# A change to a kernel

A Trainium2 kernel in raw Bass. Each change is traced through the code before it is run; then its result is given, and at the end why.

## The inputs

From the reference program:

~~~python
kernel_name = 'mk_macaron_d1_jaxref_r8_8325b7'
~~~

The reference program's inputs, by name, type and shape:

~~~text
L0_attn_x: float32 [32, 256, 128]
L0_attn_A_log: float32 [128, 16]
L0_attn_B_param: float32 [128, 16]
L0_attn_C_param: float32 [128, 16]
L0_attn_log_dt: float32 [128]
L0_attn_in_w: float32 [256, 128]
L0_attn_in_b: float32 [256]
L0_attn_out_w: float32 [128, 128]
L0_attn_out_b: float32 [128]
L0_attn_ln_g: float32 [128]
L0_attn_ln_b: float32 [128]
L0_ffn_gamma_x: float32 [128]
L0_ffn_gamma_slot: float32 [128]
L0_ffn_slot_embeds: float32 [8, 64, 128]
L0_ffn_w1: float32 [128, 512]
L0_ffn_w2: float32 [512, 128]
~~~

## The kernel

This version passes the check below. Parts that the changes do not touch are left out, as marked.

~~~python
import math
from contextlib import ExitStack
import concourse.bass as bass
from concourse import mybir
F32 = mybir.dt.float32
F32R = mybir.dt.float32r
F16 = mybir.dt.float16
BF16 = mybir.dt.bfloat16
ALU = mybir.AluOpType
ACT = mybir.ActivationFunctionType
AX = mybir.AxisListType.X
P = 128
LN_EPS = 1e-5
RMS_EPS = 1e-12
LOG_A_MIN = math.log(1e-8)
DT_MIN, DT_MAX = 1e-4, 1.0
CLIP = 10.0
HALF = 4096.0
WIDE = 32768.0
SHIFT = math.log(HALF)
ROUND = 2.0 ** -8
def macaron_kernel(nc, x_in, A_log, B_param, C_param, log_dt, in_w, in_b, out_w, out_b,
                   ln_g, ln_b, gamma_x, gamma_slot, slot_embeds, w1, w2, out):
    NB, SEQ, D = x_in.shape
    TT = SEQ // P
    NT = NB * TT
    NS = A_log.shape[1]
    SLOTS = slot_embeds.shape[0] * slot_embeds.shape[1]
    ST = SLOTS // P
    HID = w1.shape[1]
    HT = HID // P
    assert D == P and TT == 2 and ST == 4 and HT == 4 and NB % 2 == 0
    CH = 8
    NCH = D // CH
    RING = 10
    BANKS = 8
    EARLY = 5
    LAG0 = SEQ // 2 - 1
    KP = 384
    XCH = 8
    XB = NB // XCH
    x_dram = x_in.rearrange("b (h p) d -> p (b h) d", p=P)
    out_dram = out.rearrange("b (h p) d -> p (b h) d", p=P)
    resp_dram = nc.dram_tensor("resp_dram", [D, 2, KP], F16, kind="Internal")
    ctx = ExitStack()
    with ctx:
        def sb(name, shape, dt=F32, where=ctx):
            return where.enter_context(nc.sbuf_tensor(name, shape, dt))
        def psum(name, shape):
            return ctx.enter_context(nc.psum_tensor(name, shape, F32))
        def sem(name):
            return ctx.enter_context(nc.semaphore(name))
# ... lines 53 to 70 left out
        new_mv = sb("new_mv", [P, TT, 2])
        mix_var = sb("mix_var", [P, 2, 2, TT])
        mix_scale = sb("mix_scale", [P, 2, TT])
        res2 = sb("res2", [P, TT, D])
        nmean = sb("nmean", [P, NT])
        rstd = sb("rstd", [P, NT])
        mhalf = sb("mhalf", [P, ST])
        bn6 = sb("bn6", [P, 2, 6])
        bnm = sb("bnm", [P, 2, 6])
# ... lines 80 to 94 left out
        ncm = sb("ncm", [P, 2, ST], F32)
        rowmax = sb("rowmax", [P, TT], F32)
        nrowmax = sb("nrowmax", [P, TT], F32)
        rowsum = sb("rowsum", [P, 2, TT], F32)
        rrow = sb("rrow", [P, TT], F32)
# ... lines 100 to 178 left out
        LT = bankT[:, :, :].rearrange("p a (s t) -> p (a s) t", t=SEQ)
        SC = 130
# ... lines 181 to 191 left out
        inT_s = sem("inT_s")
        bias_s, ones_s, rstd_s, EcTh_s, proch_s = (sem(n) for n in ("bias_s", "ones_s", "rstd_s", "EcTh_s", "proch_s"))
        n2_s, nrm_s, in_row, inT_ps, mix_set = (sem(n) for n in ("n2_s", "nrm_s", "in_row", "inT_ps", "mix_set"))
        ssm_exp, logA_s, powers_s, cbs_s = (sem(n) for n in ("ssm_exp", "logA_s", "powers_s", "cbs_s"))
# ... lines 196 to 199 left out
        mbn_s, mag_s, mvar_s = (sem(n) for n in ("mbn_s", "mag_s", "mvar_s"))
        xn_s, xT_ps, xTh_s, xT_s = (sem(n) for n in ("xn_s", "xT_ps", "xTh_s", "xT_s"))
        LT_ps, L_ps, Ld_ps = (sem(n) for n in ("LT_ps", "L_ps", "Ld_ps"))
        cmax_s, ncmax_s, rmax_s, nrmax_s = (sem(n) for n in ("cmax_s", "ncmax_s", "rmax_s", "nrmax_s"))
        Ec_s, EcT_ps, EcT_s = (sem(n) for n in ("Ec_s", "EcT_ps", "EcT_s"))
        Ed_s = [sem(f"Ed{t}_s") for t in range(TT)]
# ... lines 206 to 221 left out
        def steps(eng, body, first, loop_from, loop_to, last):
            for i in range(first, loop_from):
                body(i, i % 2, lambda k, i=i: 0 <= i + k < NB)
            with eng.Fori(0, (loop_to - loop_from) // 2, 1) as j:
                for p in range(2):
                    body(j * 2 + (loop_from + p), (loop_from + p) % 2, lambda k: True)
            for i in range(loop_to, last + 1):
                body(i, i % 2, lambda k, i=i: 0 <= i + k < NB)
        def h_bank(k):
            return (bankH[:, 0, :], bankH[:, 1, :], bankM[:, 0, :], bankH[:, 0, :])[k]
        def i_is(i, n):
            return type(i) is int and i == n
        def tile(t, n=1):
            return x[:, bass.ds(t, n), :]
        FFN1 = dict(first=-3, loop_from=3, loop_to=NB - 3, last=NB + 2)
        FFN2 = dict(first=-4, loop_from=2, loop_to=NB - 4, last=NB - 1)
        def split3(eng, out_ap, ah, al, bh, bl, stop=True, start=True):
            eng.matmul(out_ap, ah, bh, start=start, stop=False)
            eng.matmul(out_ap, ah, bl, start=False, stop=False)
            return eng.matmul(out_ap, al, bh, start=False, stop=stop)
        def toep_slot(s):
            return toep_early[:, s, :, :, :] if s < EARLY else toep_late[:, s - EARLY, :, :, :]
        def toeplitz(s, c, part, lag):
            return toep_slot(s)[:, c, part, lag:lag + P]
        def u_part(part, b):
            v = u[:, :, part, :].rearrange("p c (h b) -> p h c b", h=2)
            return v[:, :, :, bass.ds(b, 1)].rearrange("p h c o -> p h (c o)")
        u32 = u[:, :, :, :].rearrange("p c s n -> p (c s n)").bitcast(F32).rearrange("p (c n) -> p c n", n=2 * NB)
        def y_of(c, n):
            return u32[:, bass.ds(c, n), :]
        def conv_bank(g):
            b = (bankH, bankM, bankL, bankT)[g % BANKS // 2]
            return b[:, g % 2, :].rearrange("p (c n) -> p c n", n=2 * NB)
        def conv_chunks(chunk):
            for g in range(NCH):
                chunk(g, g % RING)
        @block.sync
        def _(sp):
# ... lines 260 to 283 left out
            for c in range(NCH):
# ... lines 285 to 287 left out
                if c >= RING:
                    sp.wait_ge(conv_ps, c - RING + 1)
                for part in range(2):
                    src = bass.AP(resp_dram, c * CH * 2 * KP + part * KP,
                                  [[1, P], [2 * KP, CH], [1, SEQ]])
                    sp.dma_start(toep_slot(s)[:, :, part, :], src).then_inc(toep_s[s], 16)
            with sp.Fori(0, NB // 2, 1) as j:
                sp.wait_ge(x_s, j * 2 + (NB + 2))
                sp.dma_start(out_dram[:, bass.ds(j * 4, 4), :], x[:, bass.ds(j * 4, 4), :]).then_inc(stored, 16)
            sp.wait_ge(stored, 16 * (NB // 2))
        @block.gpsimd
        def _(pool):
            pool.memset(ident[:, :], 0.0).then_inc(consts, 1)
            pool.memset(identb[:, :], 0.0).then_inc(consts, 1)
            pool.memset(flip[:, :], 0.0).then_inc(consts, 1)
            pool.wait_ge(consts, 3)
            for m in (ident, identb):
                pool.affine_select(out=m[:, :], in_=m[:, :], compare_op=ALU.not_equal, fill=1.0, base=0,
                                   pattern=[[-1, P]], channel_multiplier=1).then_inc(consts, 1)
            pool.affine_select(out=flip[:, :], in_=flip[:, :], compare_op=ALU.not_equal, fill=1.0, base=1 - P,
                               pattern=[[1, P]], channel_multiplier=1).then_inc(consts, 1)
            pool.iota(lags[:, :], pattern=[[1, SEQ]], base=0, channel_multiplier=0,
                      allow_small_or_imprecise_dtypes=True).then_inc(consts, 1)
            pool.memset(mhalf[:, :], -0.5).then_inc(consts, 1)
            pool.memset(half[:, :], 0.5).then_inc(consts, 1)
            pool.memset(mone[:, :], -1.0).then_inc(consts, 1)
            pool.memset(zero[:, :], 0.0).then_inc(consts, 1)
            pool.wait_ge(consts, 11)
            count = [0]
            def link(ins):
                count[0] += 1
                ins.then_inc(pool_seq, 1)
                pool.wait_ge(pool_seq, count[0])
            pool.wait_ge(se_floor, 1)
            pool.tensor_tensor(sef[:, :], ms[:, :], mhalf[:, :], ALU.pow).then_inc(se_scale, 1)
            def decay():
                pool.wait_ge(ssm_exp, 2)
                link(pool.tensor_scalar(dt[:, :], expdt[:, :], DT_MIN, DT_MAX, ALU.max, ALU.min))
                link(pool.tensor_scalar(logA[:, :], expA[:, :], dt[:, 0:1], -1.0, ALU.mult, ALU.mult))
                pool.tensor_scalar(logA[:, :], logA[:, :], LOG_A_MIN, 0.0, ALU.max, ALU.min).then_inc(logA_s, 1)
            def gains():
                link(pool.tensor_tensor(cb[:, :], Bp[:, :], Cp[:, :], ALU.mult))
                link(pool.tensor_scalar(cb[:, :], cb[:, :], dt[:, 0:1], None, ALU.mult))
                link(pool.tensor_tensor(cbn[:, :], cb[:, :], cb[:, :], ALU.mult))
                link(pool.tensor_tensor(cbn[:, :], cbn[:, :], half[:, :], ALU.pow))
                n = NS // 2
                while n:
                    link(pool.tensor_tensor(cbn[:, 0:n], cbn[:, 0:n], cbn[:, n:2 * n], ALU.add))
                    n //= 2
                link(pool.tensor_scalar(cbs[:, :], cbn[:, 0:1], 1e-18, 1.01 / HALF, ALU.max, ALU.mult))
                link(pool.tensor_tensor(rcbs[:, :], cbs[:, :], mone[:, :], ALU.pow))
                pool.tensor_scalar(cb[:, :], cb[:, :], rcbs[:, 0:1], None, ALU.mult).then_inc(cbs_s, 1)
                pool.wait_ge(cbs_s, 1)
            def response(q):
                n = NS // 4
                pool.wait_ge(powers_s, (q + 1) * n)
                mine = powers[:, q * n:(q + 1) * n, :]
                link(pool.tensor_tensor(mine, mine, cb[:, q * n:(q + 1) * n].unsqueeze(2).to_broadcast([P, n, SEQ]),
                                        ALU.mult))
                while n > 1:
                    n //= 2
                    link(pool.tensor_tensor(mine[:, 0:n, :], mine[:, 0:n, :], mine[:, n:2 * n, :], ALU.add))
                if q > 0:
                    so_far = powers[:, 0, :] if q == 1 else resp[:, :]
                    link(pool.tensor_tensor(resp[:, :], so_far, mine[:, 0, :], ALU.add))
            def response_parts():
                pool.memset(respp[:, :, 0:LAG0], 0.0).then_inc(resp_s, 1)
                pool.memset(respp[:, :, LAG0 + SEQ:KP], 0.0).then_inc(resp_s, 1)
                pool.tensor_copy(respp[:, 0, LAG0:LAG0 + SEQ], resp[:, :]).then_inc(resp_s, 1)
                pool.wait_ge(resp_s, 3)
                pool.tensor_tensor(respp[:, 1, LAG0:LAG0 + SEQ], resp[:, :], respp[:, 0, LAG0:LAG0 + SEQ],
                                   ALU.subtract).then_inc(resp_s, 1)
            def centred(dst, b, done, value):
                t = b * TT
                pool.tensor_tensor(dst, tile(t, TT), nmean[:, bass.ds(t, TT)].unsqueeze(2).to_broadcast([P, TT, D]),
                                   ALU.add).then_inc(done, 1)
                pool.wait_ge(done, value)
            def ffn_scale(base, i, par, has):
                if has(3):
                    pool.wait_ge(var_s, i + (base + 4))
                    pool.tensor_tensor(scale_x[:, 1 - par, :], floor_var[:, 1 - par, :], mhalf[:, 0:TT], ALU.pow)\
                        .then_inc(scale_s, 1)
            def xn_parts(base, i, par, has):
                if has(2):
                    pool.wait_ge(xn_s, i + (base + 3))
                    if has(0):
                        pool.wait_ge(slots_ps, i + (base + 1))
                    pool.tensor_tensor(xnh[:, par, :, 0:D], xn[:, par, :, :],
                                       zero[:, :].unsqueeze(2).to_broadcast([P, TT, D]), ALU.add).then_inc(xnh_s, 1)
                    pool.wait_ge(xnh_s, i + (base + 3))
                    pool.tensor_tensor(xnl[:, par, :, :], xn[:, par, :, :], xnh[:, par, :, 0:D], ALU.subtract)\
                        .then_inc(xnp_s, 1)
            def body1(i, par, has):
                if has(-2):
                    pool.wait_ge(mscale_s, i - 1)
                    if has(-3):
                        pool.wait_ge(mT_ps, i - 2)
                    centred(xc[:, :, :], i - 2, xc_s, i - 1)
                    pool.tensor_tensor(xm[:, :, :], xc[:, :, :], mix_scale[:, par, :].unsqueeze(2).to_broadcast([P, TT, D]),
                                       ALU.mult).then_inc(xm_s, 1)
                xn_parts(0, i, par, has)
                if i_is(i, 0):
                    pool.wait_ge(n2_s, 1)
                    pool.tensor_tensor(nrm[:, :], n2[:, :], mhalf[:, 0:1], ALU.pow).then_inc(nrm_s, 1)
                ffn_scale(0, i, par, has)
                if i_is(i, -3):
                    decay()
                if has(-1):
                    pool.wait_ge(mvar_s, 2 * i)
                    pool.tensor_tensor(mix_scale[:, 1 - par, :], mix_var[:, 0, 1 - par, :], mhalf[:, 0:TT],
                                       ALU.pow).then_inc(mscale_s, 1)
                    pool.tensor_tensor(rstd[:, bass.ds((i - 1) * TT, TT)], mix_var[:, 1, 1 - par, :], mhalf[:, 0:TT],
                                       ALU.pow).then_inc(rstd_s, 1)
                if i_is(i, -2):
                    gains()
                if i_is(i, -1):
                    pool.wait_ge(b2_s, 1)
                    pool.tensor_tensor(rb[:, :], b2[:, :], mhalf[:, 0:1], ALU.pow).then_inc(rb_s, 1)
                if i_is(i, 0):
                    for q in range(3):
                        response(q)
                if i_is(i, 1):
                    response(3)
                if i_is(i, 2):
                    response_parts()
            def residual(i, has):
                c = i + 4
                if has(3):
                    pool.wait_ge(upd_s, c)
                centred(res[:, :, :], c, rc_s, i + 5)
                pool.tensor_tensor(res2[:, :, :], res[:, :, :],
                                   rstd[:, bass.ds(c * TT, TT)].unsqueeze(2).to_broadcast([P, TT, D]),
                                   ALU.mult).then_inc(res_s, 1)
                pool.wait_ge(res_s, i + 5)
                pool.tensor_tensor(resb[:, :, :], res2[:, :, :], obias[:, :].unsqueeze(1).to_broadcast([P, TT, D]),
                                   ALU.add).then_inc(resb_s, 1)
            def body2(i, par, has):
                if i_is(i, -4):
                    residual(i, has)
                    pool.wait_ge(z_s, NB)
                    pool.wait_ge(y_s, NCH + BANKS)
                if has(4):
                    if has(3):
                        pool.wait_ge(ygT_ps, i + 4)
                    y = u32[:, :, :].rearrange("p c (h b) -> p h c b", h=2)[:, :, :, bass.ds(i + 4, 1)]
                    pool.tensor_tensor(yg[:, :, :], y.rearrange("p h c o -> p h (c o)"),
                                       z[:, :, bass.ds(i + 4, 1), :].rearrange("p h o c -> p h (o c)"),
                                       ALU.mult).then_inc(yg_s, 1)
                    if not i_is(i, -4):
                        residual(i, has)
                xn_parts(NB, i, par, has)
                ffn_scale(NB, i, par, has)
            steps(pool, body1, **FFN1)
            pool.wait_ge(mT_ps, NB)
            pool.wait_ge(rstd_s, NB)
            steps(pool, body2, **FFN2)
        @block.scalar
        def _(act):
            act.dma_start(gslot[:, :], gamma_slot.partition_broadcast(P)).then_inc(w_g, 16)
            act.dma_start(gxrow[:, :], gamma_x.partition_broadcast(P)).then_inc(w_g, 16)
            act.dma_start(gxcol[:, :], gamma_x.rearrange("(d o) -> d o", o=1)).then_inc(w_w1, 16)
            act.wait_ge(w_se, 16)
            for s in range(ST):
                e = act.activation(sq[:, s, :], raw_se[:, s, :], ACT.Square, accum_out=ss[:, s:s + 1])
            e.then_inc(se_sum, 1)
            act.wait_ge(w_ssm, 64)
            act.activation(expA[:, :], Alog[:, :], ACT.Exp).then_inc(ssm_exp, 1)
            act.activation(expdt[:, :], ldt[:, :], ACT.Exp).then_inc(ssm_exp, 1)
            act.wait_ge(w_w1, 32)
            act.activation(w1h[:, :], raw_w1[:, :], ACT.Copy, scale=gxcol[:, 0:1]).then_inc(w1h_s, 1)
            act.activation(w1sq[:, :], raw_w1[:, :], ACT.Square, scale=gxcol[:, 0:1], accum_out=w1sum[:, :])\
               .then_inc(wsum_s, 1)
            act.wait_ge(w_w2, 16)
            act.activation(w2sq[:, :, :], raw_w2[:, :, :], ACT.Square).then_inc(wsum_s, 1)
            act.wait_ge(logA_s, 1)
            act.wait_ge(consts, 7)
            for n in range(NS):
                act.activation(powers[:, n, :], lags[:, :], ACT.Exp, scale=logA[:, n:n + 1]).then_inc(powers_s, 1)
            def second_half(base, i):
                act.wait_ge(sT_ps, i + (base + 1))
                act.activation(sTh[:, :], bankM[:, 0, :], ACT.Copy).then_inc(sTh_s, 1)
                for k in range(HT):
                    act.wait_ge(h_ps[k], i + (base + 1))
                    act.activation(hT[:, k, :], h_bank(k), ACT.Gelu).then_inc(gelu_s[k], 1)
            def combine_weights(base, i, nxt):
                act.wait_ge(nrmax_s, i + (base + 2))
                for t in range(TT):
                    e = act.activation(E_c[:, t, :], bankL[:, t, :], ACT.Exp, bias=nrowmax[:, t:t + 1],
                                       accum_out=rowsum[:, nxt, t:t + 1])
                e.then_inc(Ec_s, 1)
            def parts(base, i, nxt, has):
                if has(0):
                    act.wait_ge(proc_ps, i + (base + 1))
                    act.activation(proch[:, :, :].rearrange("p s d -> p (s d)"), bankH[:, 1, :], ACT.Copy)\
                       .then_inc(proch_s, 1)
                if has(1):
                    act.wait_ge(Ld_ps, i + (base + 2))
                    act.activation(E_dh[:, :, :], bankL[:, :, :], ACT.Exp).then_inc(Edh_s, 1)
                    for t in range(TT):
                        act.activation(E_d[:, t, :], bankL[:, t, :], ACT.Exp).then_inc(Ed_s[t], 1)
            def transposed_weights(base, i, nxt):
                act.wait_ge(EcT_ps, i + (base + 2))
                act.activation(E_cTh[:, nxt, :, :], LT, ACT.Copy, scale=HALF).then_inc(EcTh_s, 1)
            def body1(i, par, has):
                if has(0):
                    second_half(0, i)
                if has(1):
                    combine_weights(0, i, 1 - par)
                if has(-2):
                    act.wait_ge(mT_ps, i - 1)
                    act.activation(mT[:, :], bankH[:, 0, :], ACT.Copy).then_inc(mT_s, 1)
                parts(0, i, 1 - par, has)
                if has(-2):
# ... lines 501 to 505 left out
                    act.activation(sig[:, :, :], uz[:, :, 1, :], ACT.Exp, scale=-1.0).then_inc(e_s, 1)
                    act.activation(z[:, :, bass.ds(i - 2, 1), :].rearrange("p h o c -> p h (o c)"), uz[:, :, 1, :],
                                   ACT.Copy).then_inc(zc_s, 1)
                if has(1):
                    transposed_weights(0, i, 1 - par)
            def body2(i, par, has):
                if has(0):
                    second_half(NB, i)
                if has(1):
                    combine_weights(NB, i, 1 - par)
                if has(4):
                    act.wait_ge(ygT_ps, i + 5)
                    act.activation(mT[:, 0:SEQ], bankH[:, 0, 0:SEQ], ACT.Copy).then_inc(ygT_s, 1)
                parts(NB, i, 1 - par, has)
                if has(1):
                    transposed_weights(NB, i, 1 - par)
            steps(act, body1, **FFN1)
            act.sem_inc(y_s, BANKS)
            def take_y(g, s):
                act.wait_ge(conv_ps, g + 1)
                act.activation(y_of(g * CH, CH), conv_bank(g), ACT.Copy).then_inc(y_s, 1)
            conv_chunks(take_y)
            steps(act, body2, **FFN2)
        @block.vector
        def _(dve):
            count = [0]
            def link(ins):
                count[0] += 1
                ins.then_inc(dve_seq, 1)
                dve.wait_ge(dve_seq, count[0])
            for h in range(2):
                e = dve.memset(xnh[:, h, :, D:D + 1], 1.0)
            dve.memset(ones[:, :], 1.0).then_inc(ones_s, 1)
            link(dve.memset(brep[:, 0:P], 0.0))
            link(dve.memset(brep[0:1, 0:P], 1.0))
            link(dve.memset(brep[64:65, 0:P], 1.0))
            dve.tensor_copy(oneh[:, :], brep[:, 0:P]).then_inc(ones_s, 1)
            dve.wait_ge(w_g, 32)
            dve.wait_ge(w_se, 16)
            link(dve.tensor_tensor(gslot[:, :], gslot[:, :], gxrow[:, :], ALU.mult))
            dve.tensor_tensor(se_n[:, :, :], raw_se[:, :, :],
                              gslot[:, :].unsqueeze(1).to_broadcast([P, ST, D]), ALU.mult).then_inc(se_row, 1)
            dve.wait_ge(se_sum, 1)
            dve.tensor_scalar(ms[:, :], ss[:, :], 1.0 / D, RMS_EPS * RMS_EPS / D, ALU.mult, ALU.max).then_inc(se_floor, 1)
            def slots_scale():
                dve.wait_ge(se_row, 1)
                dve.wait_ge(se_scale, 1)
                for s in range(ST):
                    e = dve.tensor_scalar(se_n[:, s, :], se_n[:, s, :], sef[:, s:s + 1], None, ALU.mult)
                e.then_inc(se_row, 1)
            def slots_parts():
                dve.wait_ge(seT_ps, 1)
                link(dve.tensor_copy(seh[:, :], bankH[:, 0, :]))
                dve.tensor_tensor(sel[:, :], bankH[:, 0, :], seh[:, :].bitcast(F32), ALU.subtract).then_inc(se_s, 1)
            def w1_parts():
                dve.wait_ge(w_w1, 32)
                dve.wait_ge(w1h_s, 1)
                link(dve.tensor_scalar(w1g[:, :], raw_w1[:, :], gxcol[:, 0:1], None, ALU.mult))
                dve.tensor_tensor(w1l[:, :], w1g[:, :], w1h[:, :].bitcast(F32), ALU.subtract).then_inc(w1_s, 1)
            def in_rows():
                dve.wait_ge(w_io, 112)
                link(dve.tensor_tensor(inw[:, :, :], raw_in[:, :, :],
                                       brow[:, :].unsqueeze(1).to_broadcast([P, 2, D]), ALU.mult))
                link(dve.reduce_sum(bias[:, :], inw[:, :, :], AX))
                link(dve.tensor_tensor(bias[:, :], bias[:, :], inb[:, :], ALU.add))
                link(dve.tensor_tensor(inw[:, :, :], raw_in[:, :, :],
                                       grow[:, :].unsqueeze(1).to_broadcast([P, 2, D]), ALU.mult))
                link(dve.tensor_tensor(insq[:, 0, :], inw[:, 0, :], inw[:, 0, :], ALU.mult))
                link(dve.reduce_sum(n2[:, :], insq[:, 0, :], AX))
                dve.tensor_scalar(n2[:, :], n2[:, :], float(D) * 1.01, 1e-30, ALU.mult, ALU.max).then_inc(n2_s, 1)
            def in_scale():
                dve.wait_ge(n2_s, 1)
                dve.wait_ge(nrm_s, 1)
                link(dve.tensor_scalar(nbias[:, :], bias[:, 0:1], -1.0, None, ALU.mult))
                link(dve.tensor_tensor(nbias[:, :], bias[:, 0:1], nbias[:, :], ALU.max))
                link(dve.scalar_tensor_tensor(out=ubound[:, :], in0=n2[:, :], scalar=nrm[:, 0:1], in1=nbias[:, :],
                                              op0=ALU.mult, op1=ALU.add))
                link(dve.tensor_scalar(ubound[:, :], ubound[:, :], 1.0 / HALF, None, ALU.mult))
                link(dve.reciprocal(rub[:, :], ubound[:, :]))
                link(dve.tensor_scalar(inw[:, 0, :], inw[:, 0, :], rub[:, 0:1], None, ALU.mult))
                link(dve.tensor_scalar(bias[:, 0:1], bias[:, 0:1], rub[:, 0:1], None, ALU.mult))
                dve.wait_ge(cbs_s, 1)
                dve.tensor_scalar(oscale[:, :], ubound[:, :], cbs[:, 0:1], None, ALU.mult).then_inc(in_row, 1)
            def in_parts():
                dve.wait_ge(inT_ps, 1)
                dve.tensor_copy(brep[:, :], bankH[:, 0, 0:2 * D]).then_inc(bias_s, 1)
                dve.tensor_copy(inT[:, :], bankM[:, 0, 0:2 * D])
                dve.tensor_scalar(outT[:, :], bankM[:, 0, 2 * D:3 * D], oscale[:, 0:1], None, ALU.mult)\
                   .then_inc(inT_s, 1)
            def bias_parts():
                dve.wait_ge(bias_s, 1)
                link(dve.tensor_copy(binh[:, :], brep[:, :]))
                link(dve.tensor_tensor(brep[:, :], brep[:, :], binh[:, :].bitcast(F32), ALU.subtract))
                dve.tensor_copy(binh[64:P, :], brep[64:P, :]).then_inc(mix_set, 1)
            def proc_bound():
                dve.wait_ge(bound_ps, 1)
                link(dve.reduce_max(w2max[:, :], bankH[:, 1, 0:D], AX))
                link(dve.tensor_tensor(b2[:, :], w2max[:, :], bankH[:, 1, D:D + 1], ALU.mult))
                dve.tensor_scalar(b2[:, :], b2[:, :], D * 1.01 / (WIDE * WIDE), 1e-30, ALU.mult, ALU.max)\
                   .then_inc(b2_s, 1)
            def w2_scale():
                dve.wait_ge(rb_s, 1)
                dve.wait_ge(w_w2, 16)
                dve.tensor_scalar(w2s[:, :, :], raw_w2[:, :, :], rb[:, 0:1], None, ALU.mult).then_inc(w2_s, 1)
                link(dve.reciprocal(bscale[:, :], rb[:, :]))
                link(dve.tensor_scalar(cscale[:, :], bscale[:, :], 0.5 / HALF, None, ALU.mult))
            def silu_z(i):
                z_b = z[:, :, bass.ds(i - 3, 1), :].rearrange("p h o c -> p h (o c)")
                dve.wait_ge(e_s, i - 2)
                dve.tensor_scalar(upd[:, :, :], sig[:, :, :], 1.0, None, ALU.add).then_inc(e1_s, 1)
                dve.wait_ge(e1_s, i - 2)
                dve.reciprocal(rsig[:, :, :], upd[:, :, :]).then_inc(sig_s, 1)
                dve.wait_ge(sig_s, i - 2)
                dve.wait_ge(zc_s, i - 2)
                dve.tensor_tensor(z_b, z_b, rsig[:, :, :], ALU.mult).then_inc(z_s, 1)
            def ffn_body(base, i, par, has):
                first = base == 0
                nxt = 1 - par
                if has(1):
                    if first and has(-1):
                        dve.wait_ge(x_s, i)
                    if not first and has(3):
                        dve.wait_ge(mixed, i + 4)
                    dve.wait_ge(L_ps, i + (base + 2))
                    dve.reduce_max(rowmax[:, :], bankL[:, :, :], AX).then_inc(rmax_s, 1)
                    dve.wait_ge(LT_ps, i + (base + 2))
                    dve.reduce_max(colmax[:, :], LT, AX).then_inc(cmax_s, 1)
                    dve.wait_ge(rmax_s, i + (base + 2))
                    dve.tensor_scalar(nrowmax[:, :], rowmax[:, :], -1.0, None, ALU.mult).then_inc(nrmax_s, 1)
                    dve.wait_ge(cmax_s, i + (base + 2))
                    for k, slack in enumerate((ROUND, -ROUND)):
                        e = dve.tensor_scalar(ncm[:, k, :], colmax[:, :], -1.0 - slack, SHIFT, ALU.mult, ALU.add)
                    e.then_inc(ncm_s, 1)
                    dve.wait_ge(ncm_s, i + (base + 2))
                    dve.tensor_tensor(ncolmax[:, :], ncm[:, 0, :], ncm[:, 1, :], ALU.min).then_inc(ncmax_s, 1)
                elif first and has(-1):
                    dve.wait_ge(x_s, i)
                elif not first and has(3):
                    dve.wait_ge(mixed, i + 4)
                if first and i_is(i, 1):
                    in_scale()
                if has(2):
                    dve.wait_ge(xT_ps, i + (base + 3))
                    dve.tensor_copy(xTh[:, par, :], bankM[:, 1, 0:SEQ]).then_inc(xTh_s, 1)
                    dve.wait_ge(xTh_s, i + (base + 3))
                    dve.tensor_tensor(xTl[:, par, :], bankM[:, 1, 0:SEQ], xTh[:, par, :].bitcast(F32),
                                      ALU.subtract).then_inc(xT_s, 1)
                if first and i_is(i, -2):
                    slots_parts()
                if first and i_is(i, -1):
                    proc_bound()
                    w1_parts()
                if has(3):
                    if first and type(i) is int and (i + 3) % XB == 0:
                        dve.wait_ge(x_in_s[(i + 3) // XB], 16)
                    if first and i_is(i, 2):
                        for c in range((i + 3) // XB + 1, XCH):
                            dve.wait_ge(x_in_s[c], 16)
                    for t in range(TT):
                        e = dve.bn_stats(bn6[:, t, :], tile((i + 3) * TT + t).rearrange("p o d -> p (o d)"))
                    e.then_inc(bn_s, 1)
                again = first and has(-1)
                if again:
                    for t in range(TT):
                        e = dve.bn_stats(bnm[:, t, :], tile((i - 1) * TT + t).rearrange("p o d -> p (o d)"))
                    e.then_inc(mbn_s, 1)
                if first and i_is(i, 0):
                    in_rows()
                if first and i_is(i, 2):
                    bias_parts()
                draining = type(i) is int and i >= NB
                if first and has(-3) and not draining:
                    silu_z(i)
                if has(3):
                    dve.wait_ge(bn_s, i + (base + 4))
                if again:
                    dve.wait_ge(mbn_s, i)
                if has(0):
                    dve.wait_ge(proch_s, i + (base + 1))
                    dve.tensor_tensor(procl[:, :, :].rearrange("p s d -> p (s d)"), bankH[:, 1, :],
                                      proch[:, :, :].rearrange("p s d -> p (s d)"), ALU.subtract).then_inc(proc_s, 1)
                if has(3):
                    for t in range(TT):
                        e = dve.bn_aggr(mean_var[:, nxt, t, :], bn6[:, t, :])
                    e.then_inc(mv_s, 1)
                if again:
                    for t in range(TT):
                        e = dve.bn_aggr(new_mv[:, t, :], bnm[:, t, :])
                    e.then_inc(mag_s, 1)
                if has(3):
                    dve.wait_ge(mv_s, i + (base + 4))
                    dve.tensor_scalar(floor_var[:, nxt, :], mean_var[:, nxt, :, 1],
                                      LN_EPS * RMS_EPS * RMS_EPS / D, None, ALU.max).then_inc(var_s, 1)
                if again:
                    dve.wait_ge(mag_s, i)
                    dve.tensor_scalar(mix_var[:, 0, nxt, :], new_mv[:, :, 1], 1.0 + LN_EPS, LN_EPS * LN_EPS,
                                      ALU.mult, ALU.add)
                    dve.tensor_scalar(mix_var[:, 1, nxt, :], new_mv[:, :, 1], LN_EPS, None, ALU.add).then_inc(mvar_s, 1)
                    dve.tensor_scalar(nmean[:, bass.ds((i - 1) * TT, TT)], new_mv[:, :, 0], -1.0, None, ALU.mult)\
                       .then_inc(mvar_s, 1)
                if first and i_is(i, 1):
                    in_parts()
                if first and has(-3) and draining:
                    silu_z(i)
                side = not first and has(4)
                if has(1):
                    for t in range(TT):
                        dve.wait_ge(Ed_s[t], i + (base + 2))
                        e = dve.tensor_tensor(E_dl[:, t, :], E_d[:, t, :], E_dh[:, t, :], ALU.subtract)
                    e.then_inc(Edl_s, 1)
                if first and has(-2):
                    uz = bankM[:, 0, :].rearrange("p (h r c) -> p h r c", h=2, r=2)
                    dve.wait_ge(uh_s, i - 1)
                    dve.wait_ge(zc_s, i - 1)
                    dve.tensor_tensor(u_part(1, i - 2), uz[:, :, 0, :], u_part(0, i - 2), ALU.subtract).then_inc(u_s, 1)
                if side:
                    dve.wait_ge(resb_s, i + 5)
                    dve.wait_ge(o_ps, i + 5)
                    dve.tensor_tensor(upd[:, :, :], bankM[:, 0, 0:SEQ].rearrange("p (h d) -> p h d", h=2),
                                      resb[:, :, :], ALU.add).then_inc(upd_s, 1)
                if has(1):
                    dve.wait_ge(slots_ps, i + (base + 2))
                    dve.reciprocal(rslot[:, :, :], slot_ps[:, :, :, D]).then_inc(rslot_s, 1)
                    dve.wait_ge(Ec_s, i + (base + 2))
                    dve.reciprocal(rrow[:, :], rowsum[:, nxt, :]).then_inc(rrow_s, 1)
                    dve.wait_ge(rslot_s, i + (base + 2))
                    for a in range(2):
                        dve.tensor_tensor(slots_n[:, 2 * a:2 * a + 2, :], slot_ps[:, a, :, 0:D],
                                          rslot[:, a, :].unsqueeze(2).to_broadcast([P, 2, D]), ALU.mult)\
                           .then_inc(slots_s[a], 1)
                if has(1):
                    dve.wait_ge(EcTh_s, i + (base + 2))
                    dve.scalar_tensor_tensor(out=E_cTl[:, nxt, :, :], in0=LT, scalar=HALF, in1=E_cTh[:, nxt, :, :],
                                             op0=ALU.mult, op1=ALU.subtract).then_inc(EcT_s, 1)
                    dve.wait_ge(sTh_s, i + (base + 2))
                    dve.tensor_tensor(sTl[:, :], bankM[:, 0, :], sTh[:, :].bitcast(F32), ALU.subtract).then_inc(sT_s, 1)
                if side:
                    dve.wait_ge(upd_s, i + 5)
                    dve.tensor_scalar(updc[:, :, :], upd[:, :, :], CLIP, -CLIP, ALU.min, ALU.max).then_inc(updc_s, 1)
                if first and i_is(i, -1):
                    w2_scale()
                if has(1):
                    dve.wait_ge(rrow_s, i + (base + 2))
                    dve.tensor_scalar(hrrow[:, nxt, :], rrow[:, :], cscale[:, 0:1], None, ALU.mult).then_inc(hrrow_s, 1)
                if side:
                    dve.wait_ge(updc_s, i + 5)
                    dve.tensor_tensor(tile((i + 4) * TT, TT), tile((i + 4) * TT, TT), updc[:, :, :], ALU.add)\
                       .then_inc(mixed, 1)
                if first and i_is(i, -3):
                    slots_scale()
                if has(3):
                    dve.wait_ge(scale_s, i + (base + 4))
                    for t in range(TT):
                        e = dve.tensor_scalar(xn[:, nxt, t, 0:D].unsqueeze(1), tile((i + 3) * TT + t),
                                              mean_var[:, nxt, t, 0:1], scale_x[:, nxt, t:t + 1],
                                              ALU.subtract, ALU.mult)
                    e.then_inc(xn_s, 1)
                if has(0):
                    dve.wait_ge(hrrow_s, i + (base + 1))
                    dve.wait_ge(out_ps, i + (base + 1))
                    for t in range(TT):
                        n = i * TT + t
                        e = dve.scalar_tensor_tensor(out=tile(n), in0=bankM[:, 1, t * D:(t + 1) * D].unsqueeze(1),
                                                     scalar=hrrow[:, par, t:t + 1], in1=tile(n),
                                                     op0=ALU.mult, op1=ALU.add)
                    e.then_inc(x_s, 1)
            steps(dve, lambda i, par, has: ffn_body(0, i, par, has), **FFN1)
            steps(dve, lambda i, par, has: ffn_body(NB, i, par, has), **FFN2)
        @block.tensor
        def _(pe):
            def combine(par, t):
                dst = bankM[:, 1, t * D:(t + 1) * D]
                for s in range(ST):
                    eh, el = (m[:, par, s, t * P:(t + 1) * P] for m in (E_cTh, E_cTl))
                    pe.matmul(dst, eh, proch[:, s, :], start=(s == 0), stop=False)
                    pe.matmul(dst, eh, procl[:, s, :], start=False, stop=False)
                    e = pe.matmul(dst, el, proch[:, s, :], start=False, stop=(s == ST - 1))
                return e
            def set_up_slots():
                pe.wait_ge(se_row, 2)
                for s in range(ST):
                    e = pe.transpose(bankH[:, 0, s * P:(s + 1) * P], se_n[:, s, :], ident[:, :])
                e.then_inc(seT_ps, 1)
                pe.wait_ge(ones_s, 1)
                pe.wait_ge(wsum_s, 2)
                for k in range(HT):
                    pe.matmul(bankH[:, 1, 0:D], ones[:, :], w2sq[:, k, :], start=(k == 0), stop=(k == HT - 1))
                pe.matmul(bankH[:, 1, D:D + 1], ones[:, :], w1sum[:, :], start=True, stop=True).then_inc(bound_ps, 1)
            def set_up_mixer():
                pe.wait_ge(in_row, 1)
                pe.wait_ge(w_io, 112)
                for r in range(2):
                    pe.transpose(bankM[:, 0, r * D:(r + 1) * D], inw[:, r, :], ident[:, :])
                    pe.matmul(bankH[:, 0, r * D:(r + 1) * D], bias[:, r:r + 1].to_broadcast([P, P]), ident[:, :],
                              start=True, stop=True)
                pe.transpose(bankM[:, 0, 2 * D:3 * D], raw_out[:, :], ident[:, :]).then_inc(inT_ps, 1)
            def logits_begin(base, i, nxt):
                pe.wait_ge(xT_s, i + (base + 2))
                if base == 0 and i_is(i, -1):
                    pe.wait_ge(se_s, 1)
                pe.matmul(bankL[:, 0, :], xTh[:, nxt, 0:P], seh[:, :], start=True, stop=False)
            def logits_end(base, i, par, has):
                nxt = 1 - par
                pe.matmul(bankL[:, 0, :], xTh[:, nxt, 0:P], sel[:, :], start=False, stop=False)
                pe.matmul(bankL[:, 0, :], xTl[:, nxt, 0:P], seh[:, :], start=False, stop=True)
                split3(pe, bankL[:, 1, :], xTh[:, nxt, P:SEQ], xTl[:, nxt, P:SEQ], seh[:, :], sel[:, :])\
                    .then_inc(L_ps, 1)
                if has(0):
                    pe.wait_ge(EcT_s, i + (base + 1))
                for s in range(ST):
                    e = pe.matmul(LT[:, s, :], seh[:, s * P:(s + 1) * P], xTh[:, nxt, :], start=True, stop=True)
                e.then_inc(LT_ps, 1)
            def ffn_body(base, i, par, has):
# ... lines 819 to 824 left out
                if has(0):
                    if first and i_is(i, 2):
                        pe.wait_ge(inT_s, 1)
                    if first and has(-3):
                        pe.wait_ge(u_s, i - 2)
                    if not first:
                        pe.wait_ge(upd_s, min(i + 4, NB) if type(i) is int else i + 4)
                    for s in range(ST):
# ... lines 833 to 838 left out
                if has(0):
                    pe.wait_ge(sT_s, i + (base + 1))
                    if first and i_is(i, 0):
                        pe.wait_ge(w1_s, 1)
                        pe.wait_ge(w2_s, 1)
# ... lines 844 to 848 left out
                if has(2):
# ... lines 850 to 856 left out
                    e.then_inc(xT_ps, 1)
                if first and i_is(i, -2):
                    set_up_slots()
                if has(0):
# ... lines 861 to 881 left out
                if has(1):
# ... lines 883 to 888 left out
                    e.then_inc(Ld_ps, 1)
                    if first and i_is(i, 1):
                        set_up_mixer()
                    for s in range(ST):
# ... lines 893 to 895 left out
                if side and first:
                    pe.wait_ge(mT_s, n_side)
                    if i_is(i, 2):
                        pe.wait_ge(mix_set, 1)
                        pe.wait_ge(ones_s, 2)
                    if not has(0):
                        pe.wait_ge(u_s, i - 2)
                    for t in range(TT):
# ... lines 904 to 909 left out
                    e.then_inc(uz_ps, 1)
                if side and not first:
                    pe.wait_ge(ygT_s, n_side)
                    if not has(0) and has(3):
                        pe.wait_ge(upd_s, i + 4)
                    for t in range(TT):
# ... lines 916 to 918 left out
                def slots_passes(parts, first_pass, last_pass):
                    for s in range(ST):
                        dst = slot_ps[:, s // 2, s % 2, :]
                        for n, (ed, xp, cols) in enumerate(parts):
                            for t in range(TT):
                                e = pe.matmul(dst[:, 0:cols], ed[:, t, s * P:(s + 1) * P], xp[:, nxt, t, :],
                                              start=(first_pass and s % 2 == 0 and n == 0 and t == 0),
                                              stop=(last_pass and t == TT - 1), skip_group_check=True)
                    return e
                if has(1):
                    pe.wait_ge(Edh_s, i + (base + 2))
                    pe.wait_ge(xnp_s, i + (base + 2))
                    if has(0):
                        pe.wait_ge(proc_s, i + (base + 1))
                    if first and i_is(i, -1):
                        pe.wait_ge(b2_s, 1)
                    if first and i_is(i, 1):
                        pe.wait_ge(bias_s, 1)
                    if side:
# ... lines 938 to 949 left out
            def project(k):
                for s in range(ST):
                    e = pe.matmul(bankH[:, 1, s * D:(s + 1) * D], hT[:, k, s * P:(s + 1) * P], w2s[:, k, :],
                                  start=(k == 0 and s == 0), stop=(k == HT - 1), skip_group_check=True)
                return e
# ... lines 955 to 958 left out
            def convolve(g, s):
                pe.wait_ge(toep_s[s], g // RING * 32 + 32)
                pe.wait_ge(y_s, g + 1)
                for c in range(CH):
                    dst = conv_bank(g)[:, c, :]
                    uc = u[:, bass.ds(g * CH + c, 1), :, :]
                    uh = uc[:, :, 0, :].rearrange("p o n -> p (o n)")
                    ul = uc[:, :, 1, :].rearrange("p o n -> p (o n)")
# ... lines 967 to 977 left out
_INS = ['L0_attn_x', 'L0_attn_A_log', 'L0_attn_B_param', 'L0_attn_C_param', 'L0_attn_log_dt', 'L0_attn_in_w',
        'L0_attn_in_b', 'L0_attn_out_w', 'L0_attn_out_b', 'L0_attn_ln_g', 'L0_attn_ln_b', 'L0_ffn_gamma_x',
        'L0_ffn_gamma_slot', 'L0_ffn_slot_embeds', 'L0_ffn_w1', 'L0_ffn_w2']
def kernel(**inputs):
# ... lines 982 to 987 left out
    for name in _INS:
        a = _np.ascontiguousarray(inputs[name])
        arrays[f"in_{name}"] = a
        args.append(nc.dram_tensor(f"in_{name}", a.shape, _mybir.dt.from_np(a.dtype), kind="ExternalInput").ap())
    args.append(nc.dram_tensor("out_x", inputs['L0_attn_x'].shape, _mybir.dt.from_np(_np.dtype("float32")),
# ... lines 993 to 996 left out
~~~

## The check

Each version is built for the chip and then run in the instruction-level simulator with its race detector on. The run must end, and the outputs must be finite and agree with the reference within bounds. A version can fail by a data race, a semaphore race, a deadlock, NaN or inf, wrong values, a read of memory that it has not written, or a refusal by the build. The simulator fills memory that was never written with NaN and refuses most reads of bytes that still belong to an earlier tile.

## Change 1, to the kernel above

~~~diff
--- before.py
+++ after.py
@@ -385,6 +385,8 @@
                     centred(xc[:, :, :], i - 2, xc_s, i - 1)
                     pool.tensor_tensor(xm[:, :, :], xc[:, :, :], mix_scale[:, par, :].unsqueeze(2).to_broadcast([P, TT, D]),
                                        ALU.mult).then_inc(xm_s, 1)
+                    pool.tensor_tensor(rstd[:, bass.ds((i - 2) * TT, TT)], mix_var[:, 1, par, :], mhalf[:, 0:TT],
+                                       ALU.pow).then_inc(rstd_s, 1)
                 xn_parts(0, i, par, has)
                 if i_is(i, 0):
                     pool.wait_ge(n2_s, 1)
@@ -396,8 +398,6 @@
                     pool.wait_ge(mvar_s, 2 * i)
                     pool.tensor_tensor(mix_scale[:, 1 - par, :], mix_var[:, 0, 1 - par, :], mhalf[:, 0:TT],
                                        ALU.pow).then_inc(mscale_s, 1)
-                    pool.tensor_tensor(rstd[:, bass.ds((i - 1) * TT, TT)], mix_var[:, 1, 1 - par, :], mhalf[:, 0:TT],
-                                       ALU.pow).then_inc(rstd_s, 1)
                 if i_is(i, -2):
                     gains()
                 if i_is(i, -1):
@@ -618,6 +618,9 @@
                 dve.wait_ge(sig_s, i - 2)
                 dve.wait_ge(zc_s, i - 2)
                 dve.tensor_tensor(z_b, z_b, rsig[:, :, :], ALU.mult).then_inc(z_s, 1)
+            def negate_rowmax(base, i):
+                dve.wait_ge(rmax_s, i + (base + 2))
+                dve.tensor_scalar(nrowmax[:, :], rowmax[:, :], -1.0, None, ALU.mult).then_inc(nrmax_s, 1)
             def ffn_body(base, i, par, has):
                 first = base == 0
                 nxt = 1 - par
@@ -628,10 +631,13 @@
                         dve.wait_ge(mixed, i + 4)
                     dve.wait_ge(L_ps, i + (base + 2))
                     dve.reduce_max(rowmax[:, :], bankL[:, :, :], AX).then_inc(rmax_s, 1)
+                    ahead = i_is(i, -1)
+                    if ahead:
+                        negate_rowmax(base, i)
                     dve.wait_ge(LT_ps, i + (base + 2))
                     dve.reduce_max(colmax[:, :], LT, AX).then_inc(cmax_s, 1)
-                    dve.wait_ge(rmax_s, i + (base + 2))
-                    dve.tensor_scalar(nrowmax[:, :], rowmax[:, :], -1.0, None, ALU.mult).then_inc(nrmax_s, 1)
+                    if not ahead:
+                        negate_rowmax(base, i)
                     dve.wait_ge(cmax_s, i + (base + 2))
                     for k, slack in enumerate((ROUND, -ROUND)):
                         e = dve.tensor_scalar(ncm[:, k, :], colmax[:, :], -1.0 - slack, SHIFT, ALU.mult, ALU.add)
~~~

### Trace

1. Hunks in order.
- Hunk 1: pool `body1`, `has(-2)` block gains the `rstd` pow: writes `rstd[:, (i-2)*TT : +TT]`, reads `mix_var[:, 1, par, :]` and `mhalf`, increments `rstd_s`.
- Hunk 2: the same pow leaves the `has(-1)` block, where it read `mix_var[:, 1, 1 - par, :]` after `pool.wait_ge(mvar_s, 2 * i)`.
- Hunk 3: new DVE helper `negate_rowmax`: waits on `rmax_s`, reads `rowmax`, writes `nrowmax`, increments `nrmax_s`.
- Hunk 4: at `i == -1` the helper runs before the `LT_ps` wait and the `colmax` reduce; on other trips it stays in place.

2. Indices. DVE step i (`again`) writes `mix_var[:, 1, nxt, :]` for batch i-1, with `nxt = 1 - par`. Step 1 writes slot 0 (batch 0), step 2 slot 1 (batch 1), step 3 slot 0 (batch 2). Pool step 2 reads slot `par` = 0 into `rstd[:, 0:2]`, step 3 reads slot 1 into `rstd[:, 2:4]`, and step NB+1 covers batch NB-1. Batch and slot match. `rstd_s` still reaches NB for `pool.wait_ge(rstd_s, NB)` ahead of `residual`. Engine and operands are unchanged.

3. Is the read after its write? Pool step 1 waits `mvar_s >= 2`. DVE step 1 gives the first increment on the `mix_var[:, 1]` write and the second on `nmean`. Pool step i therefore has batch i-2 in hand through the wait of step i-1. Closed.

4. Can DVE overwrite the slot before the moved read ends? Pool step i reads slot `par`. DVE step i+1 has `nxt = par` and writes `mix_var[:, 1, nxt, :]` for batch i. A chain is needed from the pow's completion to that write. DVE never waits on `rstd_s`, so the chain must pass through a later pool instruction or wait.

5. Steady trip, i = 5. Pool order: `centred`, `xm` (`xm_s`), the `rstd` pow, then `xn_parts`: the `xnh` write, `pool.wait_ge(xnh_s, 8)`, and the `xnl` write with `xnp_s`, which reaches 8. DVE step 5 waits `scale_s >= 9`, raised by `ffn_scale` of pool step 5, issued after the pow. DVE step 6 then writes slot 1. The Trainium skill, "GPSIMD Engine Reference", states that each Q7 core works on its own 16 partitions and starts the next instruction as soon as it finishes its share of the one before, and that an instruction completes when reads and writes are done on all eight cores. So completion of the later pow implies each core has passed its `rstd` read. Steady trips are ordered.

6. Drain trips, where `has` is exact from `loop_to = NB - 3`. `ffn_scale` needs `has(3)`, so it runs for i ≤ NB-4. `xn_parts` needs `has(2)`, so it runs for i ≤ NB-3. DVE's last `mix_var` write is at step NB (`has(-1)`). The pairs left are pool NB-3 with DVE NB-2, pool NB-2 with DVE NB-1, and pool NB-1 with DVE NB.

7. Pool NB-3 against DVE NB-2. `xnp_s` reaches NB in pool step NB-3. `pe.wait_ge(xnp_s, i + (base + 2))` asks for NB at PE step NB-2. In DVE step NB-2 the `mix_var` write precedes the `slots_ps` wait. The PE waits ahead of the write are `L_ps`, `LT_ps` and, through `proch_s`, `proc_ps`; the `xnp_s` wait is printed late in the PE step, beside `slots_passes`. The `e_s` wait in `silu_z` (batch NB-5) depends on `xm_s` from pool step NB-3, which is incremented before the pow. No printed line closes this pair, though the PE order is partly left out.

8. Pool NB-2 against DVE NB-1, slot 0 (NB even). After the pow, pool step NB-2 holds only `pool.wait_ge(mvar_s, 2 * i)` and the `mix_scale` pow on `mscale_s`. Only pool waits on `mscale_s` in the printed lines, at step NB-1, ahead of `xm`. DVE step NB-1 runs `silu_z` before the write, since `draining` is false, with `e_s >= NB-3`. That is batch NB-4, whose `xm` comes from pool step NB-2, issued just before the pow. The chain stops one instruction short. The last `xnp_s` value (NB) and the last `scale_s` value (NB) both come from earlier pool steps. The `xm_s` of step NB-1 feeds batch NB-3, which DVE first needs at `uh_s`/`zc_s >= i - 1`, after the write. The old position had a step of margin: the read in pool step NB-3 preceded that `xm`. The read of slot 0 and DVE's overwrite are now unordered.

9. Pool NB-1 against DVE NB. Here `draining` moves `silu_z` after the write, and `x_s >= NB` depends on `out_ps` of PE step NB-1, tied at most to `xm_s` of pool step NB-1. That increment again precedes the pow, so this pair is open too. The PE lines that wait on `xm_s` are left out.

10. Hunks 3 and 4. At i = -1 the wait is `rmax_s >= base + 1`, directly after the increment that gives it, for base 0 and base NB; both loops leave i = -1 unrolled. The earlier reader of `nrowmax` is `combine_weights` of the previous trip. For base 0 there is none. For base NB, DVE has passed `dve.wait_ge(Ec_s, ...)` for it long before. Counts are unchanged, and no deadlock arises.

11. Weighing. The `rowmax` reorder is sound, and the moved pow is right in values, counts and steady trips. In the drain of FFN1, pool's read of `mix_var[:, 1, par, :]` has no printed order against the next DVE write to that slot. The forecast is a write-after-read data race, met by step NB-1 at the latest.

Verdict before the run: it fails with a data race (chance of passing: 17 in 100).

### Result

The version failed with a data race.

~~~text
RaceCondition: Single-core race (core 0)
WRITE(mix_var) without proper synchronization with prior op READ(mix_var) which is Pool instruction #268, but this WRITE is only synchronized with Pool instructions through #267.
Prior Instruction I-398 :  PL TensorTensor out=[dt.float32@rstd_set+58:[[64, 128], [1, 2]]] in=[dt.float32@mix_var_set+6:[[8, 128], [1, 2]], dt.float32@mhalf_set:[[4, 128], [1, 2]]] op=AluOpType.pow  update:S[rstd_s]++1
Current Instruction I-1899 : DVE TensorScalarPtr out=[dt.float32@mix_var_set+6:[[8, 128], [1, 2]]] in=[dt.float32@new_mv_set+1:[[4, 128], [2, 2]], 0.00001] op0=AluOpType.add reverse0=False op1=AluOpType.bypass reverse1=False apply_transpose=False is_tensor_scalar_addr=False is_scalar_tensor_tensor=False is_tensor_tensor_scan=False negate_second_output=False  update:S[mvar_s]++1
~~~

## Trying a fix

Step 9 found this fault. Offset 58 in `rstd` is batch 29, so the read is Pool step 31; the row of 64 gives NB = 32. The write to `mix_var` offset 6 is DVE step 32. #267 is `xm`, #268 the pow behind it.

~~~diff
--- before.py
+++ after.py
@@ -384,8 +384,8 @@
                         pool.wait_ge(mT_ps, i - 2)
                     centred(xc[:, :, :], i - 2, xc_s, i - 1)
+                    pool.tensor_tensor(rstd[:, bass.ds((i - 2) * TT, TT)], mix_var[:, 1, par, :], mhalf[:, 0:TT],
+                                       ALU.pow).then_inc(rstd_s, 1)
                     pool.tensor_tensor(xm[:, :, :], xc[:, :, :], mix_scale[:, par, :].unsqueeze(2).to_broadcast([P, TT, D]),
                                        ALU.mult).then_inc(xm_s, 1)
-                    pool.tensor_tensor(rstd[:, bass.ds((i - 2) * TT, TT)], mix_var[:, 1, par, :], mhalf[:, 0:TT],
-                                       ALU.pow).then_inc(rstd_s, 1)
                 xn_parts(0, i, par, has)
                 if i_is(i, 0):
~~~

The DVE write is already ordered after `xm`, #267. With the pow in front of `xm`, the same chain covers the pow, in every trip. The pow still follows the `mvar_s` wait of the step before, and `rstd_s` still reaches NB. No wait or count is added, so no deadlock is expected. The remaining risk is a fault in the second FFN loop that the race hid; the `nrowmax` reorder there looks sound. Chance of passing: 94 in 100.

The patched version passed the check.

The pass confirms that ordering the pow ahead of `xm` closes the reported pair, and so that the DVE write stands behind `xm`. This cures the fault with no added wait; the patched version was not run on a chip. It gives up only the place of `xm` ahead of the pow; the pow stays in the later step. The `negate_rowmax` reorder passed along with it, but no run tested it alone.

## Why change 1 failed

The rule comes from the message: a write must be ordered after the last read of its bytes, and order behind the instruction issued just before that read is not enough.

Through step 31, DVE waits on `proch_s` before this write. ACT raises `proch_s` after `act.wait_ge(mT_ps, i - 1)`, which likely follows `xm` of the same pool step (the PE wait is left out), and so follows the previous pow. At step 32 `has(0)` is false, and DVE inherits only `xm` of step 31. In the passing kernel this read stood in pool step 30, ahead of that `xm`.

The Trainium skill, "Trainium Architecture — The Big Picture", calls unsynchronised access by two engines a real hazard. On a chip a late pow would give batch 29 the variance of batch 31 (not run).

The trace in hindsight. Step 9 named the reported pair, pool 31 against DVE 32; step 11 leaned on step 8 instead.

Step 8, "now unordered", and "first needs at `uh_s`/`zc_s`": DVE step 31 waits `proch_s >= 32` before the write, behind ACT's `mT_ps >= 30`, likely behind `xm` of pool step 31. That pair went unreported.

Step 11, "met by step NB-1 at the latest": it was met at step NB = 32.

Step 7's doubt likely closes the same way, with `proch_s >= 31` and `mT_ps >= 29`. Steps 7 to 9 rested on left-out PE waits. The patched version keeps the `negate_rowmax` reorder and passes, which agrees with step 10.

To carry over. When a read of a two-slot buffer moves one pipeline step later, trace the order from that read to the next write of its slot on every drain step, through all engines. Waits guarded by `has(k)` vanish there, and the last write may be left with none that covers the read.
